# A change to a kernel

A Trainium2 kernel in raw Bass. Each change is traced through the code before it is run; then its result is given, and at the end why.

## The inputs

From the reference program:

~~~python
kernel_name = 'mk_seq_preln_d2_jaxref_r8_21b268'
~~~

The reference program's inputs, by name, type and shape:

~~~text
L0_attn_token_embeddings: float32 [8, 512, 128]
L0_attn_splat_positions: float32 [64, 128]
L0_attn_splat_log_scales: float32 [64]
L0_attn_splat_amplitudes: float32 [64]
L0_attn_Wv: float32 [128, 128]
L0_attn_Wo: float32 [128, 128]
L0_ffn_weight: float32 [128, 128]
L0_ffn_ln_gamma: float32 [128]
L0_ffn_ln_beta: float32 [128]
L1_attn_Wqa: float32 [128, 64]
L1_attn_Wqb: float32 [64, 128]
L1_attn_Wkva: float32 [128, 32]
L1_attn_Wkvb: float32 [32, 64]
L1_attn_Wout: float32 [128, 128]
L1_attn_bout: float32 [128]
L1_ffn_w_router: float32 [16, 128]
L1_ffn_gate_up_proj: float32 [16, 128, 512]
L1_ffn_down_proj: float32 [16, 256, 128]
L1_ffn_w_gate: float32 [256, 128]
L1_ffn_w_up: float32 [256, 128]
L1_ffn_w_down: float32 [128, 256]
~~~

## The kernel

This version passes the check below. Parts that the changes do not touch are left out, as marked.

~~~python
from contextlib import ExitStack
import numpy as np
import concourse.bass as bass
from concourse import mybir
F32, BF16 = mybir.dt.float32, mybir.dt.bfloat16
I32, U32 = mybir.dt.int32, mybir.dt.uint32
ALU = mybir.AluOpType
ACT = mybir.ActivationFunctionType
AX = mybir.AxisListType.X
REDUCE_ADD, REDUCE_MAX = bass.bass_isa.ReduceOp.add, bass.bass_isa.ReduceOp.max
P = 128
B, T = 8, 512
TILES = T // P
NSPLAT = 64
H, KVH, HD = 16, 4, 8
GRP = H // KVH
QC, KC = H * HD, KVH * HD
RC = QC + KC
NE, FE = 16, 256
# ... lines 20 to 23 left out
ROW = 2 * P + 1
NOBODY = B * T
SLOTS = B * T // P + NE - 1
OUT_R = 8
FULL = (SLOTS - 2) // OUT_R
LANES, AHEAD, BEHIND = 4, 4, 10
MAX_UNITS, SCORE_UNITS = [], []
for pieces in ([(3, 0, 0, 512)], [(3, 1, 0, 512)], [(0, 0, 0, 128), (2, 0, 128, 384)], [(0, 1, 0, 128), (2, 1, 128, 384)],
               [(1, 0, 0, 256), (1, 1, 256, 256)]):
    MAX_UNITS += [(0, pieces), (1, pieces)]
for pieces in ([(0, 0, 0, 512)], [(0, 1, 0, 512)], [(1, 0, 0, 384), (3, 0, 384, 128)], [(1, 1, 0, 384), (3, 1, 384, 128)],
               [(2, 0, 0, 256), (2, 1, 256, 256)]):
    SCORE_UNITS += [(1, pieces), (0, pieces)]
UNITS = len(SCORE_UNITS)
HALF = P // 2
SHIFT_ROW = 48
SPLITS = ((0, 0), (1, 0), (2, 0), (0, 1), (1, 1), (0, 2))
RUNS = ((0, 3), (3, 2), (5, 1))
AV_ORDER = [0, 1, 3, 2]
AV_NEEDS = {0: 4, 1: 8, 3: 8, 2: 10}
MAX_BANKS, SC_BANKS = 3, 2
W_RING = UNITS
PLAN = {(0, 1): [('SPLITA', 1)],
# ... lines 47 to 55 stand in the diff
 (1, 9): [('UP0', -1)],
 (2, 0): [('ROUTER', -1)],
 (2, 1): [('CT', 0)],
 (2, 4): [('GATE1', -1)],
 (2, 5): [('UP1', -1)],
 (2, 6): [('AVT', 0)],
 (2, 7): [('T2', 2)],
 (2, 9): [('QKV0', 2)],
 (3, 0): [('RANK', -1)],
 (3, 3): [('QKV1', 2)],
 (3, 4): [('DOWN', -1), ('CT', 1)]}
DVE_STEPS = {'AVT': [('AVT', 0)],
 'DOWN': [('DOWN', 3)],
 'GATE0': [('GATE0', 0)],
 'GATE1': [('GATE1', 0)],
 'OUTP': [('OUTP', 0), ('STATS3A', 1), ('STATS3B', 2)],
 'QKV0': [('QKV0C', 0), ('QKV0S', 0)],
 'QKV1': [('QKV1C', 0), ('QKV1S', 0)],
 'RANK': [('RANK0', 0), ('RANK1', 1), ('RANK2', 1), ('RANK3', 4)],
 'ROUTER': [('ROUTER0', 1), ('ROUTER1', 1), ('ROUTER2', 3), ('ROUTER3', 4), ('ROUTER4', 6), ('EXPERT_IN', 7)],
 'UP0': [('UP0', 0)],
 'UP1': [('UP1', 0)],
 'Y': [('Y', 0), ('STATS2A', 0), ('STATS2B', 2)]}
ACT_STEPS = {'CT': [('CT', 0)],
 'GATE0': [('GATE0', 0)],
 'GATE1': [('GATE1', 0)],
 'OT': [('OT', 0)],
 'QKV0': [('HIGH', 3), ('MID', 3)],
 'QKV1': [('HIGH', 1), ('MID', 5)],
 'ROUTER': [('ROUTER', 2)],
 'SPLITA': [('SPLITA', 0)],
 'SPLITB': [('SPLITB', 0)],
 'T2': [('T2', 0)],
 'T3': [('T3', 0)]}
POOL_STEPS = {'OUTP': [('NORM3', 8)],
 'QKV0': [('ADD', 1), ('REST', 3), ('LOW', 4)],
 'QKV1': [('ADD', 0), ('REST', 1), ('LOW', 3)],
 'ROUTER': [('EXPERT_IN', 4)],
# ... lines 94 to 100 stand in the diff
    out, n = {}, {"pre": 0, "post": 0}
    for kv in range(KVH):
        for u in range(UNITS):
            for name, off in PLAN.get((kv, u), ()):
                if (off < 0 and not prev) or (off > 0 and not nxt):
                    continue
                bank = "pre" if name in PRE_PIECES else "post"
                out.setdefault((kv, u), []).append((name, off, n[bank]))
                n[bank] += 1
    return out, n
def steps_of(order, steps):
    out = {}
    for (kv, u), pieces in order.items():
        for name, off, n in pieces:
            for step, delay in steps.get(name, ()):
                out.setdefault(divmod(kv * UNITS + u + delay, UNITS), []).append((step, name, off, n))
    return out
PRE_USES, POST_USES = plan(True, True)[1]["pre"], plan(True, True)[1]["post"]
HEAD = [("Y", 0), ("T2", 0), ("QKV0", 0), ("QKV1", 0), ("Y", 1), ("SPLITA", 0), ("SPLITB", 0),
        ("T2", 1), ("QKV0", 1), ("QKV1", 1)]
HEAD_MAX = {("T2", 1): range(0, 4), ("QKV0", 1): range(4, UNITS)}
SELECT_AT = {("SPLITB", 0): 0, ("T2", 1): 1, ("QKV0", 1): 2, ("QKV1", 1): 3}
HEAD_USES = len(HEAD) + 1
# ... lines 124 to 130 stand in the diff
    return b // 2 + b % 2
def rows_copied(item):
    kv, i = divmod(item, 3)
    if kv == 0:
        return (1, None, 2)[i]
    return 4 * kv - 2 + (1, 3, 4)[i]
def pre_use(b, n):
    return HEAD_USES + (n if isinstance(b, int) and b == 0 else FIRST_PRE + PRE_USES * (b - 1) + n)
def post_use(b, n):
    return n if isinstance(b, int) and b == 0 else FIRST_POST + POST_USES * (b - 1) + n
def tail_use(name):
    same = [x for x in TAIL if (x in PRE_PIECES) == (name in PRE_PIECES)]
    first = pre_use(B - 1, plan(True, False)[1]["pre"]) if name in PRE_PIECES else post_use(B, 0) + 1
    return first + same.index(name)
def bank_uses(name, b, kv=None):
    if isinstance(b, int) and (name, b) in HEAD:
        return HEAD.index((name, b)) + 1
    if name == "CT" and kv == 0 and isinstance(b, int) and b == 0:
        return HEAD_USES
    if name in TAIL and isinstance(b, int) and b == B - 1:
        return tail_use(name) + 1
    off = {0: 1, None: None}.get(kv, 0) if name == "CT" else next(o for v in PLAN.values() for p, o in v if p == name)
    body = b - off
    order, _ = plan(not isinstance(body, int) or body > 0, not isinstance(body, int) or body < B - 1)
    n = next(n for (slot, u), v in order.items() for p, o, n in v if p == name and (kv is None or CT_OF[slot] == kv))
    return (pre_use if name in PRE_PIECES else post_use)(body, n) + 1
# ... lines 157 to 184 left out
def build(nc, ins, out):
    ctx = ExitStack()
    with ctx:
# ... lines 188 to 196 left out
        xres = sb("xres", [P, B + 1, TILES, P])
# ... lines 198 to 204 left out
        two = range(2)
# ... lines 206 to 210 left out
        before = sb("before", [P, P], BF16)
# ... lines 212 to 233 left out
        down_t = sb("down_t", [P, 2, P])
# ... lines 235 to 281 left out
        top, pri = sb("top", [P, TILES, NE]), sb("pri", [P, TILES])
        onehot = sb("onehot", [P, TILES + 1, NE], BF16)
        place, place_s = sb("place", [P, TILES, NE]), sb("place_s", [P, TILES])
        place_i = [sb(f"place_i{i}", [P, TILES], U32) for i in two]
        th, sg = sb("th", [P, T]), sb("sg", [P, T])
        hid = sb("hid", [P, 2, T])
        rows = [sb(f"rows{i}", [P, TILES, ROW]) for i in two]
        pad_rows = sb("pad_rows", [P, ROW])
        cnt, cnt_i, ntile_i = sb("cnt", [P, NE]), sb("cnt_i", [P, NE], I32), sb("ntile_i", [P, NE], I32)
        ntile, ends = sb("ntile", [P, NE]), sb("ends", [P, NE])
        slot_no = sb("slot_no", [P, 1])
        ended, s_tmp = sb("ended", [P, NE]), sb("s_tmp", [P, NE])
        s_val = sb("s_val", [P, 6])
        s_tab, s_row = sb("s_tab", [P, 2]), sb("s_row", [2, P], I32)
        base_i = sb("base_i", [1, NE], I32)
        slot = [expert_tile([P, ROW]) for i in range(OUT_R)]
        d_xt = [expert_tile([P, P]) for i in two]
        d_th = [expert_tile([P, FE]) for i in two]
        d_h = [expert_tile([P, FE]) for i in two]
        d_ht = [expert_tile([P, FE]) for i in two]
        d_out = [expert_tile([P, P]) for i in range(OUT_R)]
        last_th, last_sg = w_ring[0:2], w_ring[2:4]
# ... lines 304 to 309 stand in the diff
        names = """w_p w_small w_ffn w_attn w_moe w_rope w_experts
            const_pool const_dve ident_ready s_dve s_act s_pe1 s_copy1 s_pe2 s_copy2 beta_part wq_ready
            x_loaded0 x_loaded1 x_loaded2 x_loaded3
            a_stats a_rstd a_mid a_xn a_xt_ps a_xt a_d2_ps a_d2 a_e_ps a_e a_gt_ps a_gt a_et a_m_ps a_m a_o_ps a_den a_x1
            a_stats2 a_rstd2 a_zn a_zt_ps a_zt a_zmax zlim_part zlim_row zlim_one zlim_all zlim
            pre_full pre_free post_full post_free
            zclip x2 arg2 arg3 a_arg a_arg2 xbias rstd2 centred2 xn2_ready rope_mul v_ready rope_add part_hi rest_lo part_mid part_lo
            sel_zero sel_ready first_ps first_rows first_keys parts_stored0 parts_stored1 parts_loaded0 parts_loaded1
# ... lines 318 to 324 stand in the diff
        block = ctx.enter_context(nc.Block())
        @block.sync
        def _(sp):
            load = lambda dst, src, sm: sp.dma_start(dst, src).then_inc(s[sm], 16)
            for q in lanes:
                load(xres[:, q], x_d[q], f"x_loaded{q}")
            load(w_in["p"][:], ins["p"], "w_p")
            with nc.allow_non_contiguous_dma(reason="columns of one value for each partition"):
                load(logs[:], ins["logs"].rearrange("(p a) -> p a", a=1), "w_small")
                load(amp[:], ins["amp"].rearrange("(p a) -> p a", a=1), "w_small")
                load(gamma_c[:], ins["gamma"].rearrange("(p a) -> p a", a=1), "w_small")
                load(beta_c[:], ins["beta"].rearrange("(p a) -> p a", a=1), "w_small")
            for n in ("wv", "wo"):
                load(w_in[n][:], ins[n], "w_attn")
            load(w_in["wffn"][:], ins["wffn"], "w_ffn")
            for n in ("wqa", "wqb", "wkva", "wkvb"):
                load(w_in[n][:], ins[n], "w_attn")
            load(w_in["bout"][:], ins["bout"].rearrange("(a f) -> a f", a=1), "w_attn")
            load(w_in["router"][:], ins["router"], "w_moe")
            load(w_in["wg"][:], ins["wg"].rearrange("(c p) f -> p c f", p=P), "w_moe")
            load(w_in["wu"][:], ins["wu"].rearrange("(c p) f -> p c f", p=P), "w_moe")
            load(w_in["wd"][:], ins["wd"], "w_moe")
            for q in lanes:
                sp.wait_ge(s[f"x_loaded{q}"], 16)
                load(xres[:, LANES + q], x_d[LANES + q], f"x_loaded{q}")
# ... lines 350 to 357 left out
            sp.wait_ge(s["pad_ready"], 1)
            sp.dma_start(rows_d[NE * CAP:NE * CAP + P, :], pad_rows[:]).then_inc(s["pads_sent"], 16)
            sp.wait_ge(s["const_pool"], 20)
            def parts_to_rows(b, par, past):
                sp.wait_ge(s["pre_free"], bank_uses("SPLITB", b))
# ... lines 363 to 376 left out
            def shift_to_rows(b, par, kv, groups):
                g = kv % 2
                sp.wait_ge(s["pre_free"], bank_uses("CT", b, kv))
# ... lines 380 to 401 left out
            sp.wait_ge(s["table"], 1)
            for e in range(PADS_SP):
                end = sp.value_load(base_i[0:1, e:e + 1], min_val=0, max_val=NE * CAP)
                sp.dma_start(rows_d[bass.ds(end, P), :], pad_rows[:]).then_inc(s["pads_sent"], 16)
            for i in two:
                sp.wait_ge(s[f"rows_sent{i}"], 16 * TILES * B // 2)
            sp.wait_ge(s["pads_sent"], 16 * (NE + 1))
            sp.wait_ge(s["table_ready"], 1)
# ... lines 410 to 424 left out
        def _(pool):
# ... lines 426 to 459 left out
            def centre1(b):
                if b >= 3:
                    pool.wait_ge(s["a_gt_ps"], b - 2)
                g.tensor_tensor(a_xn[b % 3][:], xres[:, b], wide(f_rs[:, b, 2]), ALU.add).then_inc(s["a_mid"], 1)
# ... lines 464 to 478 left out
            def res(b):
                return xres[:, b] if isinstance(b, int) else xres[:, bass.ds(b, 1)].rearrange("p a j f -> p (a j) f")
            def norm2(b):
                pool.wait_ge(s["arg2"], 2 * b + 2)
                root(rs2[:, 1], rs2[:, 0], "rstd2")
                g.tensor_tensor(xn2[:], res(b), wide(rs2[:, 2]), ALU.add).then_inc(s["centred2"], 1)
# ... lines 485 to 487 left out
            def norm3(b):
# ... lines 489 to 492 left out
                g.tensor_tensor(xn3[:], res(b), wide(rs3[:, 2]), ALU.add).then_inc(s["centred3"], 1)
# ... lines 494 to 496 left out
            def expert_in(b, par, past):
# ... lines 498 to 500 left out
                g.tensor_tensor(rows[par][:, :, 0:P], xn3[:], wide(score[:, 1]), ALU.mult).then_inc(s["expert_in"], 1)
            def values(b, par, n):
                pool.wait_ge(s["pre_free"], n)
                if not isinstance(b, int) or b >= 2:
                    pool.wait_ge(s["av_ps"], 4 * KVH * (b - 1))
                for e in two:
                    dst = vv[par][:].rearrange("p j (a e) c -> p (j a) e c", e=2)[:, :, e, 16 * e:16 * e + HD]
                    g.tensor_copy(dst, v_next[:].rearrange("p j (a e d) -> p (j a) e d", e=2, d=HD)[:, :, e]).then_inc(s["v_ready"], 1)
            def xbias(b):
                pool.wait_ge(s["centred2"], b + 1)
                xb = res(b)
                g.tensor_tensor(xb, xb, bout_rows[:].unsqueeze(1).to_broadcast([P, TILES, P]), ALU.add)\
                 .then_inc(s["xbias"], 1)
            def add(b, hf):
                if not isinstance(b, int) or 2 * b + hf:
                    pool.wait_ge(s["rest_lo"], 2 * b + hf)
                pool.wait_ge(s["rope_mul"], 6 * b + 3 * hf + 3)
                g.tensor_tensor(rot[:], rot_c[:], rot_s[:], ALU.add).then_inc(s["rope_add"], 1)
            def part_rest(b, hf):
                if not isinstance(b, int) or 2 * b + hf:
                    pool.wait_ge(s["part_lo"], 2 * b + hf)
                pool.wait_ge(s["part_hi"], 2 * b + hf + 1)
                g.tensor_tensor(rest[:], rot[:], parts[:, 2 * hf:2 * hf + 2, :, 0], ALU.subtract).then_inc(s["rest_lo"], 1)
            def part_low(b, hf):
                pool.wait_ge(s["part_mid"], 2 * b + hf + 1)
# ... lines 526 to 533 stand in the diff
                    g.tensor_tensor(idle_pool[:, 0:1], idle_pool[:, 1:2], idle_pool[:, 1:2], ALU.add)
                g.indirect_dma_start(rows_d, bass.IndirectOffsetOnAxis(place_i[par][:, j:j + 1], 0), rows[par][:, j, :],
                                     None, bounds_check=NE * CAP - 1, oob_is_err=False)\
                 .then_inc(s[f"rows_sent{par}"], 16)
            for b in two:
                norm2(b)
                xbias(b)
                for hf in two:
                    add(b, hf)
                    part_rest(b, hf)
                    part_low(b, hf)
                if b == 0:
                    values(0, 0, HEAD.index(("QKV1", 0)) + 1)
            def body(b, par, past, prev=True, nxt=True):
                steps = steps_of(plan(prev, nxt)[0], POOL_STEPS)
                before_prev = past + par - 1 if not isinstance(past, int) or prev else 0
                for kv in range(KVH):
                    for u in range(UNITS):
                        if (kv, u) in SCATTER_AT and b >= 2:
                            down_scatter(b - 2, par, SCATTER_AT[kv, u])
                        if (kv, u) == VALUES_AT and nxt:
                            values(b + 1, 1 - par, bank_uses("QKV1", b + 1))
                        for step, name, off, _ in steps.get((kv, u), ()):
# ... lines 557 to 564 left out
                            else:
                                {"ADD": add, "REST": part_rest, "LOW": part_low}[step](b + 2, int(name[3]))
# ... lines 567 to 588 left out
        def _(act):
# ... lines 590 to 605 left out
            for dst, src in ((wvt[:], bank[0][:, 0:128]), (splat_t[:], bank[0][:, 128:192]),
                             (wqat[:], bank[0][0:64, 192:320]), (wkvat[:], bank[0][0:32, 320:448]),
                             (router_t[:], bank[0][:, 448:464]), (gate_t[:], bank[1][:, 0:256]),
                             (up_t[:], bank[1][:, 256:512]), (down_t[:], bank[2][:, 0:256].rearrange("p (c f) -> p c f", c=2))):
# ... lines 610 to 633 left out
            def centre_z(b):
# ... lines 635 to 637 left out
                for j in range(TILES):
                    a.activation(a_zn[b % 2][:, j], xres[:, b, j], ACT.Identity, bias=a_rs[:, b, 3, j:j + 1], scale=a_rs[:, b, 1, j:j + 1])\
# ... lines 640 to 647 left out
            def t2(b, n):
                act.wait_ge(s["pre_full"], n + 1)
                a.copy(xt2[:], PREB[:]).then_inc(s["pre_free"], 1)
            def high(b, hf):
                act.wait_ge(s["rope_add"], 2 * b + hf + 1)
                if hf == 0 and (not isinstance(b, int) or b > 0):
                    act.wait_ge(s["pre_full"], bank_uses("SPLITB", b - 1))
# ... lines 655 to 658 left out
            def split_a(b, n, par, past):
# ... lines 660 to 662 left out
                a.copy(qt[:, 0:2], PREB[:].bitcast(BF16).rearrange("p (c t) -> p c t", c=2)).then_inc(s["pre_free"], 1)
            def split_b(b, n):
                act.wait_ge(s["pre_full"], n + 1)
                both = PREB[:].bitcast(BF16)
                a.copy(qt[:, 2], both[:, 0:T])
                a.copy(kt[:], both[0:3 * KC, T:2 * T]).then_inc(s["pre_free"], 1)
            def ct(gb, kv, n, groups):
                act.wait_ge(s["pre_full"], n + 1)
                act.wait_ge(s[f"shift_loaded{kv % 2}"], 32 * groups)
                a.copy(shift_t[kv % 2][:], PREB[:].bitcast(BF16)[0:2 * GRP * TILES, 0:P]).then_inc(s["pre_free"], 1)
            def ot(b, n):
                act.wait_ge(s["post_full"], n + 1)
                a.copy(o_t[:], POSTB[:]).then_inc(s["post_free"], 1)
            def t3(b, n):
                act.wait_ge(s["post_full"], n + 1)
                a.copy(xt3[:], POSTB[:]).then_inc(s["post_free"], 1)
# ... lines 679 to 681 left out
            def gate(b, n, hf):
                act.wait_ge(s["post_full"], n + 1)
                a.activation(th[:], POSTB[:], ACT.Tanh, scale=0.5).then_inc(s["tanh_g"], 1)
            def av_copy(b, pair):
                act.wait_ge(s["av_ps"], 4 * (KVH * b + 2 * pair + 2))
                a.copy(av_sb[pair][:], AVB[:]).then_inc(s["av_copied"], 1)
# ... lines 688 to 720 left out
            def body(b, par, past, prev=True, nxt=True):
                steps = steps_of(plan(prev, nxt)[0], ACT_STEPS)
                for kv in range(KVH):
                    for u in range(UNITS):
# ... lines 725 to 748 left out
                        if u == AV_COPY_AT and kv == 2:
                            av_copy(b, 0)
                        if u == AV_COPY_AT and kv == 0 and prev:
# ... lines 752 to 758 left out
            for name in TAIL:
                n = tail_use(name)
# ... lines 761 to 766 left out
            for hf in two:
                act.wait_ge(s["last_inner"], 2 * hf + 1)
                a.activation(last_th[hf][:], bank[2 * hf][:], ACT.Tanh, scale=0.5).then_inc(s["tanh_g"], 1)
            act.wait_ge(s["table"], 1)
            for e in range(PADS_SP, NE):
                end = act.value_load(base_i[0:1, e:e + 1], min_val=0, max_val=NE * CAP)
                a.dma_start(rows_d[bass.ds(end, P), :], pad_rows[:]).then_inc(s["pads_sent"], 16)
# ... lines 774 to 800 left out
        def _(dve):
# ... lines 802 to 821 left out
            v.tensor_reduce(small_s(3), squares[:], AX, ALU.add).then_inc(s["s_dve"], 1)
# ... lines 823 to 827 left out
            v.tensor_reduce(small[:, 8:9], w_in["wffn"][:], AX, ALU.add, apply_absolute_value=True).then_inc(s["beta_part"], 1)
# ... lines 829 to 834 left out
            def res(b):
                if isinstance(b, int):
                    return lambda j: xres[:, b, j]
                return lambda j: xres[:, bass.ds(b, 1), j].rearrange("p a f -> p (a f)")
            def front(b):
# ... lines 840 to 842 left out
                v.tensor_scalar(f_rs[:, b, 0], f_mv[:, b, :, 1], LN_EPS, None, ALU.add).then_inc(s["a_arg"], 1)
                v.tensor_scalar(f_rs[:, b, 2], f_mv[:, b, :, 0], -1.0, None, ALU.mult).then_inc(s["a_arg"], 1)
            def tables():
                dve.wait_ge(s["s_copy2"], 5)
                v.tensor_scalar(small[:, 10:11], small[:, 9:10], 1.0 / (P * P), EPS_BETA, ALU.mult, ALU.add).then_inc(s["wq_ready"], 1)
# ... lines 848 to 859 left out
                v.memset(xres[:, B], 1.0).then_inc(s["const_dve"], 1)
# ... lines 861 to 866 left out
                v.tensor_copy(pad_rows[:, 2 * P:ROW].bitcast(I32), s_val[:, 1:2].bitcast(I32)).then_inc(s["pad_ready"], 1)
                dve.wait_ge(s["s_dve"], 10)
                v.tensor_copy(e_base[:], e_start[:]).then_inc(s["s_dve"], 1)
            def distance(b):
                dve.wait_ge(s["a_d2_ps"], b + 1)
                v.tensor_scalar(a_et[b % 3], D2B[0:NSPLAT, :], small_s(2), 0.0, ALU.add, ALU.min).then_inc(s["a_d2"], 1)
# ... lines 873 to 877 left out
            def attended(b, h):
# ... lines 879 to 881 left out
                v.tensor_scalar(den[:, 0, 2 * h:2 * h + 2], o[:, :, P], EPS_SPLAT, None, ALU.add).then_inc(s["a_den"], 1)
# ... lines 883 to 885 left out
                for j in two:
                    xb = res(b)(2 * h + j)
                    v.scalar_tensor_tensor(xb, o[:, j, 0:P], den[:, 1, 2 * h + j:2 * h + j + 1], xb, ALU.mult, ALU.add)\
                     .then_inc(s["a_x1"], 1)
            def stats_z(b):
# ... lines 891 to 893 left out
                v.tensor_scalar(a_rs[:, b, 0], a_mv[:, b, :, 1], 1.0 + FFN_LN_EPS, LN_EPS * FFN_LN_EPS, ALU.mult, ALU.add)\
# ... lines 895 to 930 left out
            def y(b, n):
                dve.wait_ge(s["pre_full"], n + 1)
                xb = xres[:, b] if isinstance(b, int) else xres[:, bass.ds(b, 1)].rearrange("p a j f -> p (a j) f")
                v.scalar_tensor_tensor(xb, PREB[:].rearrange("p (j f) -> p j f", j=TILES), small[:, 5:6], xb, ALU.mult, ALU.add)\
                 .then_inc(s["pre_free"], 1)
            def stats2(b, half):
                if half == 0:
                    dve.wait_ge(s["pre_free"], bank_uses("Y", b))
# ... lines 939 to 942 left out
                v.tensor_scalar(rs2[:, 0], mv2[:, :, 1], LN_EPS, None, ALU.add).then_inc(s["arg2"], 1)
                v.tensor_scalar(rs2[:, 2], mv2[:, :, 0], -1.0, None, ALU.mult).then_inc(s["arg2"], 1)
            def qkv(b, n, hf, part):
# ... lines 946 to 948 left out
                o = PREB[:, 0:2 * (RC + KC)].rearrange("p (j f) -> p j f", j=2)
# ... lines 950 to 985 left out
            def avt(b, par, pair, n):
                dve.wait_ge(s["post_full"], n + 1)
                o = POSTB[:].rearrange("p (j h c) -> p j h c", j=TILES, h=2 * GRP)
                v.reciprocal(rden[:], o[:, :, :, HD]).then_inc(s["o_rden"], 1)
                dve.wait_ge(s["o_rden"], 2 * b + pair + 1)
                v.tensor_tensor(o_tok[par][:, :, HALF * pair:HALF * (pair + 1)].rearrange("p j (h d) -> p j h d", h=2 * GRP),
                                o[:, :, :, 0:HD], rden[:].unsqueeze(3).to_broadcast([P, TILES, 2 * GRP, HD]), ALU.mult)\
                 .then_inc(s["post_free"], 1)
            def outp(b, n):
                dve.wait_ge(s["post_full"], n + 1)
                dve.wait_ge(s["xbias"], b + 1)
                xb = xres[:, b] if isinstance(b, int) else xres[:, bass.ds(b, 1)].rearrange("p a j f -> p (a j) f")
                v.tensor_tensor(xb, POSTB[:].rearrange("p (j f) -> p j f", j=TILES), xb, ALU.add).then_inc(s["post_free"], 1)
            def stats3(b, half):
                if half == 0:
                    dve.wait_ge(s["post_free"], bank_uses("OUTP", b))
# ... lines 1002 to 1005 left out
                v.tensor_scalar(rs3[:, 0], mv3[:, :, 1], LN_EPS, None, ALU.add).then_inc(s["arg3"], 1)
                v.tensor_scalar(rs3[:, 2], mv3[:, :, 0], -1.0, None, ALU.mult).then_inc(s["arg3"], 1)
            def router(b, n, part):
                lg = POSTB[:, 0:TILES * NE].rearrange("p (j e) -> p j e", j=TILES)
# ... lines 1010 to 1013 left out
                elif part == 1:
                    dve.wait_ge(s["route"], 5 * b + 1)
                    v.tensor_tensor(top[:], lg, wide(lmax[:]), ALU.is_ge).then_inc(s["post_free"], 1)
                elif part == 2:
                    dve.wait_ge(s["post_free"], n + 1)
# ... lines 1019 to 1026 left out
            def expert_in(b, par, past):
                dve.wait_ge(s["score_tanh"], b + 1)
                v.tensor_scalar(score[:, 1], score[:, 0], 0.5, 0.5, ALU.mult, ALU.add).then_inc(s["route"], 1)
                dve.wait_ge(s[f"rows_sent{par}"], 16 * TILES * past)
                num = token_no[:, b] if isinstance(b, int) else token_no[:, bass.ds(b, 1)].rearrange("p a j -> p (a j)")
                v.tensor_copy(rows[par][:, :, 2 * P].bitcast(I32), num).then_inc(s["numbered"], 1)
            def gate(b, n, hf):
                if hf:
                    dve.wait_ge(s["pre_free"], bank_uses("UP0", b))
                dve.wait_ge(s["tanh_g"], 2 * b + hf + 1)
                v.scalar_tensor_tensor(sg[:], th[:], 1.0, POSTB[:], ALU.add, ALU.mult).then_inc(s["post_free"], 1)
            def up(b, n, hf):
                dve.wait_ge(s["post_free"], bank_uses(f"GATE{hf}", b))
                dve.wait_ge(s["pre_full"], n + 1)
                v.tensor_tensor(hid[:, hf], sg[:], PREB[:], ALU.mult).then_inc(s["pre_free"], 1)
            def rank(b, par, n, part):
                if part == 0:
                    dve.wait_ge(s["post_full"], n + 1)
                    r = POSTB[:, 0:TILES * NE].rearrange("p (j e) -> p j e", j=TILES)
                    v.tensor_tensor(place[:], r, e_base[:].unsqueeze(1).to_broadcast([P, TILES, NE]), ALU.add)\
                     .then_inc(s["place_ready"], 1)
                elif part == 1:
                    dve.wait_ge(s["place_ready"], 4 * b + 1)
                    v.tensor_tensor(e_base[:], POSTB[:, TILES * NE:(TILES + 1) * NE], e_base[:], ALU.add)\
                     .then_inc(s["post_free"], 1)
                    v.tensor_tensor(place[:], place[:], onehot[:, 0:TILES], ALU.mult).then_inc(s["place_ready"], 1)
                elif part == 2:
                    dve.wait_ge(s["place_ready"], 4 * b + 2)
                    v.tensor_reduce(place_s[:], place[:], AX, ALU.add).then_inc(s["place_ready"], 1)
# ... lines 1056 to 1058 left out
            def carry(b, par, n):
                dve.wait_ge(s["post_full"], n + 1)
                xb = xres[:, b] if isinstance(b, int) else xres[:, bass.ds(b, 1)].rearrange("p a j f -> p (a j) f")
                v.scalar_tensor_tensor(rows[par][:, :, P:2 * P], POSTB[:].rearrange("p (j f) -> p j f", j=TILES), 0.5, xb,
                                       ALU.mult, ALU.add).then_inc(s["post_free"], 1)
            for n, (name, b) in enumerate(HEAD):
                if name == "Y":
# ... lines 1066 to 1083 left out
            def body(b, par, past, prev=True, nxt=True):
                steps = steps_of(plan(prev, nxt)[0], DVE_STEPS)
                before_prev = past + par - 1 if not isinstance(past, int) or prev else 0
                for kv in range(KVH):
                    for u in range(UNITS):
# ... lines 1089 to 1093 left out
                        for name, _, off, n in steps.get((kv, u), ()):
                            pre, post = pre_use(b, n), post_use(b, n)
                            if name == "Y":
# ... lines 1097 to 1117 left out
                            elif name == "DOWN":
                                carry(b - 1, 1 - par, post)
                        if (kv, u) == CLIP_AT and nxt:
# ... lines 1121 to 1127 left out
            for name in TAIL:
                n = tail_use(name)
                if name == "OUTP":
# ... lines 1131 to 1136 left out
                    for j in range(TILES):
                        last = v.tensor_scalar(xn3[:, j], xres[:, B - 1, j], rs3[:, 2, j:j + 1], rs3[:, 1, j:j + 1], ALU.add, ALU.mult)
                    last.then_inc(s["xn3_ready"], 1)
                elif name == "ROUTER":
                    for part in range(5):
                        router(B - 1, n, part)
                    expert_in(B - 1, 1, B // 2 - 1)
                elif name == "RANK":
                    rank(B - 1, 1, n, 0)
                    rank(B - 1, 1, n, 1)
                    dve.wait_ge(s["post_free"], n + 1)
                    v.tensor_copy(base_i[:], e_base[0:1, :]).then_inc(s["table"], 1)
                    rank(B - 1, 1, n, 2)
                    rank(B - 1, 1, n, 3)
            for hf in two:
                dve.wait_ge(s["tanh_g"], 2 * B - 1 + hf)
                v.scalar_tensor_tensor(last_sg[hf][:], last_th[hf][:], 1.0, bank[2 * hf][:], ALU.add, ALU.mult).then_inc(s["last_sg"], 1)
                dve.wait_ge(s["last_sg"], hf + 1)
                dve.wait_ge(s["last_inner"], 2 * hf + 2)
                v.tensor_tensor(hid[:, hf], last_sg[hf][:], bank[2 * hf + 1][:], ALU.mult).then_inc(s["last_hid"], 1)
            v.tensor_tensor(cnt[:], e_base[:], e_start[:], ALU.subtract).then_inc(s["table"], 1)
            dve.wait_ge(s["table"], 2)
            v.tensor_scalar(cnt_i[:], cnt[:], float(P - 1), None, ALU.add).then_inc(s["table"], 1)
            dve.wait_ge(s["table"], 3)
            v.tensor_scalar(ntile_i[:], cnt_i[:], P.bit_length() - 1, None, ALU.logical_shift_right).then_inc(s["table"], 1)
            dve.wait_ge(s["table"], 4)
# ... lines 1163 to 1180 stand in the diff
            dve.wait_ge(s["table"], 14)
            v.tensor_scalar(s_tab[:, 0:1], s_val[:, 4:5], float(NE * CAP), None, ALU.min).then_inc(s["table"], 1)
            dve.wait_ge(s["table_ps"], 1)
            v.tensor_copy(s_row[:], bank[4][0:2, 0:P]).then_inc(s["table_ready"], 1)
            def d_step(n, r):
                p = r % 2
                dve.wait_ge(s["d_tanh"], n + 1)
                v.scalar_tensor_tensor(d_th[p][:], d_th[p][:], 1.0, bank[2 + p][:, 0:FE], ALU.add, ALU.mult)\
                 .then_inc(s["d_sg"], 1)
                dve.wait_ge(s["d_sg"], n + 1)
                if not isinstance(n, int) or n >= 2:
                    dve.wait_ge(s["d_ht_ps"], n - 1)
                v.tensor_tensor(d_h[p][:], d_th[p][:], bank[2 + p][:, FE:2 * FE], ALU.mult).then_inc(s["d_hid"], 1)
            def d_output(n, r, past):
                dve.wait_ge(s["d_dn_ps"], n + 1)
                dve.wait_ge(s[f"out_sent{r}"], 16 * past)
                dve.wait_ge(s[f"slot_in{r}"], 16 * past + 16)
                v.scalar_tensor_tensor(d_out[r][:], bank[6 + r % 2][:, 0:P], 0.5, slot[r][:, P:2 * P], ALU.mult, ALU.add)\
                 .then_inc(s["d_out_ready"], 1)
            def d_slot(n, r, past):
                if not isinstance(n, int) or n + 1 < SLOTS:
# ... lines 1202 to 1215 left out
        def _(pe):
            t = nc.tensor
            mm = lambda o, l, r, start=True, stop=True: t.matmul(o, l, r, start=start, stop=stop)
# ... lines 1219 to 1235 left out
            mm(bank[3][:, 0:128], wvt[:], w_in["wo"][:]).then_inc(s["s_pe2"], 1)
            mm(bank[3][:, 128:256], wqat[:], w_in["wqb"][:]).then_inc(s["s_pe2"], 1)
            mm(bank[3][:, 256:288], wkvat[:], kv_cols[:, :, 0]).then_inc(s["s_pe2"], 1)
            mm(bank[3][:, 288:320], wkvat[:], kv_cols[:, :, 1]).then_inc(s["s_pe2"], 1)
            mm(bank[3][:, 320:384], ones[0:NSPLAT, :], diag_a[:]).then_inc(s["s_pe2"], 1)
            mm(bank[3][:, 384:512], ones[0:1, :], w_in["bout"][:]).then_inc(s["s_pe2"], 1)
            pe.wait_ge(s["beta_part"], 1)
            mm(bank[2][:, 256:257], ones[:], small[:, 8:9]).then_inc(s["s_pe2"], 1)
            pe.wait_ge(s["s_copy2"], 5)
            def keep_warm(n, at=0):
                for _ in range(n):
                    mm(bank[at][:], identb[:], zt[:, B, 0:2 * P].bitcast(BF16))
            def turn_tiles(dst, src, idn=None):
                for j in range(TILES):
                    last = t.transpose(dst[:, P * j:P * j + P], src(j), ident[:])
                return last
# ... lines 1252 to 1254 left out
            def distance(b):
# ... lines 1256 to 1258 left out
                mm(D2B[0:NSPLAT, :], splat_t[:], a_xt[b % 2][:], stop=False)
                pe.wait_ge(s["a_xt"], 2 * b + 2)
                mm(D2B[0:NSPLAT, :], a_rows[:], a_sq[b % 2][:], start=False).then_inc(s["a_d2_ps"], 1)
            def turn_e(b):
# ... lines 1263 to 1265 left out
                mm(EGB[:, 0:NSPLAT], a_et[b % 3][:, 0:P], ident[0:NSPLAT, 0:NSPLAT])
                for j in range(1, TILES):
                    last = t.transpose(EGB[:, NSPLAT * j:NSPLAT * j + NSPLAT], a_et[b % 3][:, P * j:P * j + P], ident[0:NSPLAT, 0:NSPLAT])
                last.then_inc(s["a_e_ps"], 1)
            def gather(b):
                pe.wait_ge(s["a_e"], b + 1)
                for j in range(TILES):
                    last = mm(EGB[:, GT_AT:M_AT], a_xn[b % 3][:, j], a_e[b % 2][:, j], j == 0, j == TILES - 1)
                last.then_inc(s["a_gt_ps"], 1)
            def mix(b):
                pe.wait_ge(s["a_gt"], b + 1)
                mm(EGB[0:NSPLAT, M_AT:M_AT + P], a_gt[b % 2][:], wvo[:]).then_inc(s["a_m_ps"], 1)
            def attend(b, h):
# ... lines 1279 to 1281 left out
                for j in two:
                    tile = 2 * h + j
                    last = mm(OB[h][:, (P + 1) * j:(P + 1) * (j + 1)], a_et[b % 3][:, P * tile:P * tile + P], a_m[b % 2][:])
                last.then_inc(s["a_o_ps"], 1)
# ... lines 1286 to 1312 left out
            mm(EGB[:, 0:1], ones[0:1, :], zlim[0:1, 1:2]).then_inc(s["zlim_all"], 1)
# ... lines 1314 to 1319 left out
            def post_bank(n):
                if not isinstance(n, int) or n > 0:
                    pe.wait_ge(s["post_free"], n)
            def y(b, n):
                pre_bank(n)
                pe.wait_ge(s["zclip"], b + 1)
                for j in range(TILES):
                    last = mm(PREB[:, P * j:P * j + P], zc[:, P * j:P * j + P], wq[:])
                last.then_inc(s["pre_full"], 1)
            def t2(b, n):
                pre_bank(n)
                pe.wait_ge(s["xn2_ready"], b + 1)
                turn_tiles(PREB, lambda j: xn2[:, j]).then_inc(s["pre_full"], 1)
            def qkv(b, n, hf):
                pre_bank(n)
                for j in two:
                    c = P * (2 * hf + j)
                    last = mm(PREB[:, (RC + KC) * j:(RC + KC) * (j + 1)], xt2[:, c:c + P], wqkv[:])
                last.then_inc(s["pre_full"], 1)
            def split_a(b, n):
                pre_bank(n)
                pe.wait_ge(s["part_lo"], 2 * b + 2)
                both = PREB[:].bitcast(BF16)
                for c in two:
                    for j in range(TILES):
                        last = t.transpose(both[:, T * c + P * j:T * c + P * j + P], parts[:, j, 0:QC, c], identb[:])
                last.then_inc(s["pre_full"], 1)
            def split_b(b, n):
                pre_bank(n)
                both = PREB[:].bitcast(BF16)
                for j in range(TILES):
                    t.transpose(both[:, P * j:P * j + P], parts[:, j, 0:QC, 2], identb[:])
                for j in range(TILES):
                    last = t.transpose(both[0:3 * KC, T + P * j:T + P * j + P], parts[:, j, QC:RC].rearrange("p k c -> p (k c)"), identb[:])
                last.then_inc(s["pre_full"], 1)
            def ct(gb, kv, n):
                pre_bank(n)
                pe.wait_ge(s["shift_split"], 2 * (KVH * gb + kv) + 2)
                t.transpose(PREB[:].bitcast(BF16)[0:2 * GRP * TILES, 0:P], shift[kv % 2][:].rearrange("p r c n -> p (r c n)"), identb[:])\
                 .then_inc(s["pre_full"], 1)
            def avt(b, pair, n):
                post_bank(n)
                pe.wait_ge(s["av_copied"], 2 * b + pair + 1)
                turn_tiles(POSTB, lambda j: av_sb[pair][:, P * j:P * j + P]).then_inc(s["post_full"], 1)
            def ot(b, par, n):
                post_bank(n)
                turn_tiles(POSTB, lambda j: o_tok[par][:, j]).then_inc(s["post_full"], 1)
            def outp(b, n):
                post_bank(n)
                for j in range(TILES):
                    last = mm(POSTB[:, P * j:P * j + P], o_t[:, P * j:P * j + P], w_in["wout"][:])
                last.then_inc(s["post_full"], 1)
            def t3(b, n):
                post_bank(n)
                pe.wait_ge(s["xn3_ready"], b + 1)
                turn_tiles(POSTB, lambda j: xn3[:, j]).then_inc(s["post_full"], 1)
            def router(b, n):
                post_bank(n)
                for j in range(TILES):
                    last = mm(POSTB[:, NE * j:NE * j + NE], xt3[:, P * j:P * j + P], router_t[:])
                last.then_inc(s["post_full"], 1)
            def inner(b, n, w, hf, pre=False):
                (pre_bank if pre else post_bank)(n)
                mm((PREB if pre else POSTB)[:], w[:, P * hf:P * hf + P], xt3[:]).then_inc(s["pre_full" if pre else "post_full"], 1)
            def rank(b, n):
# ... lines 1385 to 1387 left out
                mm(POSTB[:, 0:(TILES + 1) * NE], before[:], hot, True, False)
                for k in range(1, TILES + 1):
                    last = mm(POSTB[:, NE * k:(TILES + 1) * NE], onesb[:], hot[:, 0:NE * (TILES + 1 - k)], False, k == TILES)
                last.then_inc(s["post_full"], 1)
            def down_shared(b, n):
                post_bank(n)
                pe.wait_ge(s["pre_free"], bank_uses("UP1", b))
                down_products()
            def down_products():
                for j in range(TILES):
                    for c in two:
                        last = mm(POSTB[:, P * j:P * j + P], hid[:, c, P * j:P * j + P], down_t[:, c], c == 0, c == 1)
                last.then_inc(s["post_full"], 1)
            def last_inner(i, w, hf):
                mm(bank[i][:], w[:, P * hf:P * hf + P], xt3[:]).then_inc(s["last_inner"], 1)
# ... lines 1403 to 1418 left out
            def max_piece(b, par, kv, u, i):
# ... lines 1420 to 1422 left out
                mm(o[:, at:at + n], q8[par][HALF * r:HALF * r + SHIFT_ROW, 2 * kv + j, P * qtile:P * qtile + P],
                   k8[par][HALF * r:HALF * r + SHIFT_ROW, kv, 0:n], i == 0, False)
            def max_mask(b, kv, u, part):
                r, pieces = MAX_UNITS[u]
                half, o = slice(HALF * r, HALF * r + HALF), diagonal(MAXB[max_bank(b, kv, u)], [at + n - P for _, _, at, n in pieces])
                if part == 0:
                    mm(o, (pick if r else identb)[half], over(causal[2 if r else 0][half], pieces), False, False)
                else:
                    mm(o[:, :, HALF:P], (identb if r else pick)[half], over(causal[0 if r else 1][half, HALF:P], pieces), False, True)\
# ... lines 1432 to 1441 left out
            def score_piece(b, par, kv, u, i):
# ... lines 1443 to 1445 left out
                rows = slice(HALF * r, HALF * r + SHIFT_ROW + 2)
                mm(o[:, at:at + n], k8[par][rows, kv, P * ktile:P * ktile + P], q8[par][rows, 2 * kv + j, P * ktile:T], i == 0, False)
            def score_mask(b, kv, u, part):
                r, pieces = SCORE_UNITS[u]
                half, o = slice(HALF * r, HALF * r + HALF), diagonal(bank[score_bank(b, kv, u)], [at for _, _, at, _ in pieces])
                if part == 0:
                    mm(o[:, :, 0:HALF], (pick if r else identb)[half], over(causal_t[2 if r else 0][half, 0:HALF], pieces), False, False)
                else:
                    mm(o, (identb if r else pick)[half], over(causal_t[0 if r else 1][half], pieces), False, True).then_inc(s["score_ps"], 1)
# ... lines 1455 to 1475 left out
            def av(b, par, kv, ktile):
# ... lines 1477 to 1483 left out
                for u, (r, pieces) in enumerate(SCORE_UNITS):
                    for k, j, at, n in pieces:
                        if k == ktile:
                            c = 32 * (2 * j + r)
                            last = t.matmul(AVB[c:c + 32, P * ktile:T], vv[par][:, ktile, kv], w_ring[u][:, at:at + n],
                                            start=kv % 2 == 0 and ktile == AV_ORDER[0], stop=kv % 2 == 1 and ktile == AV_ORDER[-1])
                last.then_inc(s["av_ps"], 1)
            def select(kv):
# ... lines 1492 to 1495 left out
                for i in range(3):
# ... lines 1497 to 1502 left out
                    if i == 1:
                        last = mm(o, sel_k[:, kv], kt[:])
                    else:
                        half = slice(HALF * (j // 4), HALF * (j // 4) + HALF)
                        for c in range(3):
                            last = mm(o, sel_q[half, j % 4, c], qt[half, c], c == 0, c == 2)
                    last.then_inc(s["first_ps"], 1)
            for n, (name, b) in enumerate(HEAD):
                keep_warm(WARM_HEAD.get((name, b), 0))
                {"Y": y, "T2": t2, "SPLITA": split_a, "SPLITB": split_b}[name](b, n) if name[0] != "Q" else qkv(b, n, int(name[3]))
# ... lines 1513 to 1519 left out
            def body(b, par, past, prev=True, nxt=True):
                order, _ = plan(prev, nxt)
                for kv in range(KVH):
                    for u in range(UNITS):
                        for name, off, n in order.get((kv, u), ()):
                            pre, post = pre_use(b, n), post_use(b, n)
                            if name == "Y":
# ... lines 1527 to 1553 left out
                            elif name == "DOWN":
# ... lines 1555 to 1570 left out
            body(B - 1, 1, B // 2 - 1, nxt=False)
            for ktile in AV_ORDER[1:]:
                av(B - 1, 1, KVH - 1, ktile)
            avt(B - 1, 1, post_use(B, 0))
            for name in TAIL:
                n = tail_use(name)
                if name == "OT":
                    ot(B - 1, 1, n)
                elif name == "OUTP":
                    outp(B - 1, n)
                    pe.wait_ge(s["max_done"], KVH * UNITS * B)
                    keep_warm(WARM_NORM)
                elif name == "T3":
                    t3(B - 1, n)
                elif name == "ROUTER":
                    router(B - 1, n)
                    last_inner(0, gate_t, 0)
                    last_inner(1, up_t, 0)
                elif name == "RANK":
                    rank(B - 1, n)
                    last_inner(2, gate_t, 1)
                    last_inner(3, up_t, 1)
# ... lines 1593 to 1604 stand in the diff
                t.transpose(bank[r % 2][:, 0:P], slot[r % OUT_R][:, 0:P], ident[:]).then_inc(s["d_xt_ps"], 1)
            def d_gate_up(n, r, e):
                pe.wait_ge(s["d_xt_ready"], n + 1)
                mm(bank[2 + r % 2][:], d_xt[r % 2][:], gate_up[:, bass.ds(e, 1)].rearrange("p a f -> p (a f)"))\
                  .then_inc(s["d_gu_ps"], 1)
            def d_turn_inner(n, r):
                pe.wait_ge(s["d_hid"], n + 1)
                for c in two:
                    last = t.transpose(bank[4 + r % 2][:, P * c:P * c + P], d_h[r % 2][:, P * c:P * c + P], ident[:])
                last.then_inc(s["d_ht_ps"], 1)
            def d_down(n, r, e):
                pe.wait_ge(s["d_ht_ready"], n + 1)
                if not isinstance(n, int) or n >= 2:
                    pe.wait_ge(s["d_out_ready"], n - 1)
                for c in two:
                    last = mm(bank[6 + r % 2][:, 0:P], d_ht[r % 2][:, P * c:P * c + P],
                              down[:, bass.ds(e, 1), c].rearrange("p a f -> p (a f)"), c == 0, c == 1)
                last.then_inc(s["d_dn_ps"], 1)
            numbers = {}
            def expert(n):
                if n not in numbers:
                    numbers[n] = pe.value_load(s_row[1:2, n:n + 1], min_val=0, max_val=NE - 1)
# ... lines 1627 to 1671 left out
~~~

## The check

Each version is built for the chip and then run in the instruction-level simulator with its race detector on. The run must end, and the outputs must be finite and agree with the reference within bounds. A version can fail by a data race, a semaphore race, a deadlock, NaN or inf, wrong values, a read of memory that it has not written, or a refusal by the build. The simulator fills memory that was never written with NaN and refuses most reads of bytes that still belong to an earlier tile.

## Change 1, to the kernel above

~~~diff
--- before.py
+++ after.py
@@ -47,9 +47,9 @@
  (0, 2): [('CT', 0)],
  (0, 3): [('SPLITB', 1)],
  (0, 5): [('AVT', -1)],
+ (0, 6): [('Y', 2)],
  (0, 8): [('OT', -1)],
  (0, 9): [('OUTP', -1)],
- (1, 3): [('Y', 2)],
  (1, 5): [('CT', 0)],
  (1, 7): [('T3', -1)],
  (1, 8): [('GATE0', -1)],
@@ -94,7 +94,7 @@
  'Y': [('NORM2', 5), ('XBIAS', 11)]}
 SCATTER_AT = {(0, 2): 0, (0, 5): 1, (0, 8): 2, (1, 1): 3}
 AV_AT = {9: [(0, 0)], 1: [(1, 1), (1, 3)], 3: [(1, 2)]}
-AV_COPY_AT, CLIP_AT, VALUES_AT = 3, (0, 6), (0, 4)
+AV_COPY_AT, CLIP_AT, VALUES_AT = 3, (0, 2), (0, 4)
 PRE_PIECES = ("Y", "T2", "QKV0", "QKV1", "SPLITA", "SPLITB", "CT", "UP0", "UP1")
 CT_OF = {0: 1, 1: 2, 2: 3, 3: 0}
 def plan(prev, nxt):
@@ -124,7 +124,7 @@
 FIRST_PRE, FIRST_POST = plan(False, True)[1]["pre"], plan(False, True)[1]["post"]
 TAIL = ["OT", "OUTP", "T3", "ROUTER", "RANK", "DOWN"]
 PADS_SP = 9
-WARM_NORM, WARM_SLOT = 16, 24
+WARM_NORM, WARM_SLOT = 16, 28
 WARM_HEAD = {("Y", 0): 3, ("T2", 0): 22, ("QKV0", 0): 2, ("QKV1", 0): 4, ("Y", 1): 6, ("SPLITA", 0): 11, ("SPLITB", 0): 4}
 WARM_SELECT = 4
 def stores(b):
@@ -304,6 +304,7 @@
         bank = [ctx.enter_context(nc.psum_tensor(f"bank{i}", [P, T], F32)) for i in range(8)]
         MAXB, SCB, AVB, PREB, POSTB = bank[0:3], bank[3:5], bank[5], bank[6], bank[7]
         SELB = bank[3:6] + bank[7:8]
+        DOWNB = [POSTB, AVB, PREB, bank[1]]
         XTB, D2B, EGB, OB, ZTB = bank[0:2], bank[2], bank[3], bank[4:6], bank[6:8]
         GT_AT = TILES * NSPLAT
         M_AT = GT_AT + NSPLAT
@@ -318,7 +319,7 @@
             max_ps max_done max_joined shift_split shift_loaded0 shift_loaded1
             score_ps exp_done av_ps av_copied o_rden stats3 rstd3 centred3 xn3_ready
             route score_tanh expert_in tanh_g place_ready numbered
-            rows_sent0 rows_sent1 pads_sent pad_ready table table_ps table_ready last_inner last_sg last_hid
+            rows_sent0 rows_sent1 pads_sent pad_ready table table_ps table_ready last_inner last_sg last_hid last_down last_rows
             slot_in0 slot_in1 slot_in2 slot_in3 slot_in4 slot_in5 slot_in6 slot_in7 d_xt_ps d_xt_ready d_gu_ps d_tanh d_sg d_hid d_ht_ps d_ht_ready d_dn_ps
             d_out_ready out_sent0 out_sent1 out_sent2 out_sent3 out_sent4 out_sent5 out_sent6 out_sent7""".split()
         s = {n: sem(n) for n in names}
@@ -526,8 +527,11 @@
                 g.tensor_tensor(parts[:, 2 * hf:2 * hf + 2, :, 2], rest[:], parts[:, 2 * hf:2 * hf + 2, :, 1], ALU.subtract)\
                  .then_inc(s["part_lo"], 1)
             def down_scatter(b, par, j):
+                if b == B - 1:
+                    pool.wait_ge(s["last_rows"], j + 1)
+                elif j == 0:
+                    pool.wait_ge(s["post_free"], bank_uses("DOWN", b))
                 if j == 0:
-                    pool.wait_ge(s["post_free"], bank_uses("DOWN", b))
                     pool.wait_ge(s["expert_in"], b + 1)
                     pool.wait_ge(s["numbered"], b + 1)
                     pool.wait_ge(s["place_ready"], 4 * b + 4)
@@ -1163,18 +1167,25 @@
             v.tensor_copy(ntile[:], ntile_i[:]).then_inc(s["table"], 1)
             dve.wait_ge(s["table"], 5)
             v.tensor_tensor_scan(ends[:], ones[:, 0:NE], ntile[:], 0.0, ALU.mult, ALU.add).then_inc(s["table"], 1)
-            carry(B - 1, 1, tail_use("DOWN"))
+            def last_carry(j):
+                dve.wait_ge(s["last_down"], j + 1)
+                v.scalar_tensor_tensor(rows[1][:, j, P:2 * P], DOWNB[j][:, 0:P], 0.5, xres[:, B - 1, j],
+                                       ALU.mult, ALU.add).then_inc(s["last_rows"], 1)
+            last_carry(0)
             dve.wait_ge(s["table"], 6)
             v.tensor_scalar(ended[:], ends[:], slot_no[:, 0:1], None, ALU.is_le).then_inc(s["table"], 1)
+            last_carry(1)
             dve.wait_ge(s["table"], 7)
             v.tensor_reduce(s_val[:, 0:1], ended[:], AX, ALU.add).then_inc(s["table"], 1)
             v.tensor_tensor(s_tmp[:], ended[:], ntile[:], ALU.mult).then_inc(s["table"], 1)
+            last_carry(2)
             dve.wait_ge(s["table"], 9)
             v.tensor_reduce(s_val[:, 1:2], s_tmp[:], AX, ALU.add).then_inc(s["table"], 1)
             v.tensor_scalar(s_tab[:, 1:2], s_val[:, 0:1], float(NE - 1), None, ALU.min).then_inc(s["table"], 1)
             dve.wait_ge(s["table"], 11)
             v.tensor_tensor(s_val[:, 2:3], slot_no[:], s_val[:, 1:2], ALU.subtract).then_inc(s["table"], 1)
             v.tensor_scalar(s_val[:, 3:4], s_val[:, 0:1], float(CAP), None, ALU.mult).then_inc(s["table"], 1)
+            last_carry(3)
             dve.wait_ge(s["table"], 13)
             v.scalar_tensor_tensor(s_val[:, 4:5], s_val[:, 2:3], float(P), s_val[:, 3:4], ALU.mult, ALU.add)\
              .then_inc(s["table"], 1)
@@ -1593,12 +1604,15 @@
                 elif name == "DOWN":
                     post_bank(n)
                     pe.wait_ge(s["last_hid"], 2)
-                    down_products()
+                    for j in range(TILES):
+                        for c in two:
+                            last = mm(DOWNB[j][:, 0:P], hid[:, c, P * j:P * j + P], down_t[:, c], c == 0, c == 1)
+                        last.then_inc(s["last_down"], 1)
             pe.wait_ge(s["table"], 15)
             t.transpose(bank[4][0:2, 0:P], s_tab[:], ident[:]).then_inc(s["table_ps"], 1)
             pe.wait_ge(s["table_ready"], 1)
             keep_warm(WARM_SLOT)
-            pe.wait_ge(s["post_free"], tail_use("DOWN") + 1)
+            pe.wait_ge(s["last_rows"], TILES)
             pe.wait_ge(s["w_experts"], 32)
             def d_turn(n, r, past):
                 pe.wait_ge(s[f"slot_in{r % OUT_R}"], 16 * (past + r // OUT_R) + 16)
~~~

### Trace

1. The diff, hunk by hunk.
 - PLAN: `('Y', 2)` goes from (1, 3) to (0, 6). It touches PREB, xres, and the pre_full/pre_free indices.
 - `CLIP_AT` goes from (0, 6) to (0, 2), touching zc and zclip.
 - `WARM_SLOT` goes from 24 to 28: more dummy matmuls on bank[0].
 - `DOWNB = [POSTB, AVB, PREB, bank[1]]` means banks 7, 5, 6, 1.
 - Two semaphores are added: last_down and last_rows.
 - `down_scatter`: for `b == B - 1` each j waits last_rows; otherwise j == 0 waits post_free.
 - DVE: the single `carry(B - 1, ...)` becomes four `last_carry(j)` spread through the table chain.
 - PE: the tail DOWN goes to four banks, one last_down increment each. The wait on post_free becomes last_rows >= 4.

2. Do the PREB use numbers change? Printed pre pieces in slot order, as far as UP0, were SPLITA (0,1), CT (0,2), SPLITB (0,3), Y (1,3), CT (1,5), UP0 (1,9). Now Y sits at (0,6), still after SPLITB and before CT (1,5). `n[bank] += 1` therefore gives Y the same n, and `bank_uses` finds it by name. The counts do not move.

3. Can Y at (0,6) wait for something issued later? PE `y` waits pre_free n, which is the ACT copy of SPLITB from (0,3), and zclip b+1 for its block. The DVE clip for that block is now at (0,2), ahead of the DVE's own Y step at (0,6). Moving Y alone would have put the clip in the same slot, after the steps, and DVE would have waited on itself; the clip moved too. There is no cycle. The body of clip is left out.

4. Is zc still being read when the clip runs four units earlier? The previous reader is Y(b+1), in body b-1 or in HEAD. DVE itself waited `pre_full, n + 1` for that Y before writing xres, so the matmuls reading zc had completed.

5. Pool steps of Y: NORM2 at (0,6)+5 = (1,1), XBIAS at (0,6)+11 = (1,7). Scatter 3 at (1,1) is issued before the steps. NORM2 waits `arg2, 2 * b + 2`, produced by DVE STATS2B at (0,8). Its xn2 write follows T2(b+1) on PE: arg2 follows Y's pre_full, and matmuls complete in program order, as the Trainium skill's TensorE page states. rs2 of the earlier block was read before xn2_ready, which T2(b+1) awaited, and Y follows that T2. At (1,7) XBIAS now precedes NORM3 (OUTP (0,9)+8). XBIAS waits only centred2, which Pool's earlier NORM2 increments, so NORM3 is merely delayed.

6. XBIAS against `outp`: OUTP(b-1) in body b waits `xbias, b + 1` for its own block, done two bodies earlier. XBIAS(b+2) at (1,7) writes a different xres block. For b = 6 the block is 8, and `xres` has B + 1 blocks, with block 8 set by memset. Nothing is uninitialised here.

7. Tail banks before the DOWN writes.
 - j = 0, bank 7: `post_bank(n)` waits for RANK's release, incremented after part 1 read POSTB; part 0's read is behind `place_ready, 4 * b + 1`.
 - j = 1, bank 5: the last reader is ACT `av_copy(B - 1, 1)`, and PE's `avt(B - 1, 1, ...)` waited `av_copied, 2 * b + pair + 1`.
 - j = 2, bank 6: body 7 has nxt=False, so its last pre piece is UP1 for block 6 at (2,5). The T2, QKV and offset-1 CT pieces drop out. `down_shared` at (3,4) waits `pre_free, bank_uses("UP1", b)`.
 - j = 3, bank 1: up0 of last_inner was read by the DVE product that increments last_hid, and PE waits `last_hid, 2`.

 All four have their reader behind a wait.

8. PSUM flags and collisions. Each pair uses `c == 0` as start and `c == 1` as stop, in separate banks. The skill's PSUM page says a start clears the whole bank's bits; no second group is open there. DVE reads bank 7 while PE writes 5, 6, 1: different banks, so no collision. keep_warm writes bank 0, whose tanh and last_sg readers precede last_hid 2. The table transpose writes bank 4, outside DOWNB.

9. Reuse after the tail: d_turn writes banks 0 and 1, d_down banks 6 and 7, d_turn_inner banks 4 and 5. `pe.wait_ge(s["last_rows"], TILES)` stands before all of them and covers the four carries' reads.

10. DVE order. After `ends` (table 6), last_carry(0) waits last_down 1; PE's DOWN needs only last_hid 2 and post_free from earlier DVE work. Table counts still run: ended 7, s_val0 8, s_tmp 9, then 10, 11, 12, 13, 14, 15. PE waits table 15 after issuing all DOWN matmuls. This is acyclic. Operands: one PSUM input, one SBUF input, immediate 0.5, output SBUF, all 128 partitions; legal.

11. rows[1]: DVE's tail `expert_in(B - 1, 1, B // 2 - 1)` waited rows_sent1 >= 16*4*3 = 192, so scatters of blocks 1, 3, 5 are done. Scatter j of block 7 waits last_rows j+1, while j = 0 also waits expert_in, numbered and place_ready for the whole tile. The row j bytes are all written before use.

12. `if b == B - 1` in down_scatter: what does it give when b is a loop value? The body calls `down_scatter(b - 2, ...)`, and code such as `not isinstance(b, int)` shows that b may be symbolic. In `bank_uses` equality is guarded, as in `isinstance(b, int) and b == 0`. If a symbolic `==` gave a truthy object, loop scatters would wait last_rows before anything increments it, and Pool would hang. If it is a plain false, the elif is taken and behaviour is as before. The pool body also has an unguarded `b >= 2`, which proves that a comparison there is accepted but not what equality returns. The class and the loop call are not printed; no fault is shown.

13. Removed post_free increment: the old carry's increment was awaited by Pool for block 7 and by PE before d_turn. Both waits are replaced, and no other printed wait reaches tail_use("DOWN") + 1. The two new names enter `names` and get semaphores.

14. Weighing: scheduling, banks and counts close. The riskiest new access is the DOWN write into bank 6, closed by `pe.wait_ge(s["pre_free"], bank_uses("UP1", b))`. The remaining doubt is the unguarded equality, which would show as a hang. The forecast is that the version passes.

Verdict before the run: it passes the check (chance of passing: 71 in 100).

### Result

The version passed the check. It also gave the right result on a Trainium2 chip.

## Why change 1 passed

A near version failed with a data race:

~~~text
PsumBankConflict: PSUM bank conflict (core 0): DVE READ(bank7) and the earlier PE WRITE(bank7) both use PSUM bank 7, partitions 0-31, and nothing orders them: the earlier instruction is PE instruction #3732 and engine DVE is only synchronized with PE instructions through #3726.
Prior Instruction I-11372 :  PE Matmult out=[dt.float32@bank7_set+384:[[512, 128], [1, 128]]] in=[dt.float32@down_t_set+128:[[256, 128], [1, 128]], dt.float32@hid_set+896:[[1024, 128], [1, 128]]] start_tensor_calc=False stop_tensor_calc=True tile_size=(128, 128) tile_position=(0, 0)  update:S[last_down]++1
[cut]
~~~

From that version to this one:

~~~diff
--- before.py
+++ after.py
@@ -305,4 +305,5 @@
         MAXB, SCB, AVB, PREB, POSTB = bank[0:3], bank[3:5], bank[5], bank[6], bank[7]
         SELB = bank[3:6] + bank[7:8]
+        DOWNB = [POSTB, AVB, PREB, bank[1]]
         XTB, D2B, EGB, OB, ZTB = bank[0:2], bank[2], bank[3], bank[4:6], bank[6:8]
         GT_AT = TILES * NSPLAT
@@ -1169,5 +1170,5 @@
             def last_carry(j):
                 dve.wait_ge(s["last_down"], j + 1)
-                v.scalar_tensor_tensor(rows[1][:, j, P:2 * P], POSTB[:, P * j:P * j + P], 0.5, xres[:, B - 1, j],
+                v.scalar_tensor_tensor(rows[1][:, j, P:2 * P], DOWNB[j][:, 0:P], 0.5, xres[:, B - 1, j],
                                        ALU.mult, ALU.add).then_inc(s["last_rows"], 1)
             last_carry(0)
@@ -1606,5 +1607,5 @@
                     for j in range(TILES):
                         for c in two:
-                            last = mm(POSTB[:, P * j:P * j + P], hid[:, c, P * j:P * j + P], down_t[:, c], c == 0, c == 1)
+                            last = mm(DOWNB[j][:, 0:P], hid[:, c, P * j:P * j + P], down_t[:, c], c == 0, c == 1)
                         last.then_inc(s["last_down"], 1)
             pe.wait_ge(s["table"], 15)
~~~

The risky place is the tail's DOWN product, now released in four parts. DVE reads part j after `dve.wait_ge(s["last_down"], j + 1)`, while PE may still be writing parts j+1 to 3. What keeps this right is `DOWNB = [POSTB, AVB, PREB, bank[1]]`: banks 7, 5, 6 and 1, so a carry never reads a bank that a later, unawaited matmul writes.

The near version had the same semaphores but put all four parts in columns of `POSTB`. Its message names a DVE read of bank7 and PE instruction #3732, a write at offset +384 (the j = 3 columns) with `S[last_down]++1`. DVE was synchronized only through #3726, six instructions earlier. At two matmuls per part that is the end of part 0, so the read is likely `last_carry(0)`. The columns are disjoint, but the PSUM page's rule is bank × quadrant, not address, and the message says the same.

In the kernel before the change one `carry` followed `post_full`, incremented after the last product, so no write was left. The former reader of each of the four banks is awaited: bank 7 by `post_bank(n)`, bank 5 through `av_copied`, bank 6 through `pre_free` in `down_shared`, bank 1 through `last_hid`. The last_rows wait guards later reuse.

The trace in hindsight. Steps 7 and 8 decided it: four released banks, and DVE reading one while PE writes others. One count in the trace is false: step 6 says XBIAS for OUTP's block was done two bodies earlier, but body b issues XBIAS(b+2) and OUTP(b-1), so it is three (blocks 0 and 1 are done before the bodies); the order that step argues still holds. Recounted: banks 7, 5, 6, 1; table increments 7 to 15; 16·4·3 = 192; NORM2 at (1,1), XBIAS at (1,7). Step 12 left open whether `b == B - 1` might be truthy for a loop value; the pass shows that this run did not hang on it, though the loop call is not printed. Steps 3 and 4 rest partly on the left-out clip body and loops. Step 13 treated the removed post_free increment correctly: both waits on it were replaced by last_rows.

To carry over. When one completion signal on a PSUM product is split so that a reader starts on the first part, check that no still-unawaited TensorE write goes to the bank being read; disjoint columns of one bank are not enough.
